# A change to a kernel

A Trainium2 kernel in raw Bass. Each change is traced through the code before it is run; then its result is given, and at the end why.

## The inputs

From the reference program:

~~~python
kernel_name = 'mk_decoder_preln_d1_seqx_r8_d9ac2f'
~~~

The reference program's inputs, by name, type and shape:

~~~text
x: float32 [1, 1024, 128]
ctx_768: float32 [1, 6404, 96]
L0_attn_Wqvk: float32 [128, 384]
L0_attn_Wo: float32 [128, 128]
L0_xattn_Wq: float32 [128, 128]
L0_xattn_bq: float32 [128]
L0_xattn_Wk: float32 [96, 128]
L0_xattn_bk: float32 [128]
L0_xattn_Wv: float32 [96, 128]
L0_xattn_bv: float32 [128]
L0_xattn_Wo: float32 [128, 128]
L0_xattn_bo: float32 [128]
L0_ffn_router_w: float32 [128, 8]
L0_ffn_router_b: float32 [8]
L0_ffn_W1: float32 [8, 128, 512]
L0_ffn_b1: float32 [8, 512]
L0_ffn_W2: float32 [8, 512, 128]
L0_ffn_b2: float32 [8, 128]
~~~

## The kernel

This version passes the check below. Parts that the changes do not touch are left out, as marked.

~~~python
from contextlib import ExitStack
import concourse.bass as bass
from concourse import mybir
F32 = mybir.dt.float32
F32R = mybir.dt.float32r
BF16 = mybir.dt.bfloat16
I32 = mybir.dt.int32
U32 = mybir.dt.uint32
ACT = mybir.ActivationFunctionType
ALU = mybir.AluOpType
AX = mybir.AxisListType
SEQ, D = 1024, 128
H = 16
HD = D // H
KV, C = 6404, 96
P = 128
NBLK = SEQ // P
HALF = 512
NHALF = SEQ // HALF
KT = KV // P
TAIL = KV - KT * P
QUADS, LANES = 4, 4
ROWS = 32
COPIES = 4
PARTS = 2
Q_SIGNS = (-1.0, 1.0, -1.0, 1.0)
K_SIGNS = (-1.0, -1.0, 1.0, 1.0)
# ... lines 28 to 33 stand in the diff
MASKED = -1e30
# ... lines 35 to 38 left out
SIDE_BANK = 6
OUT_BANK = 7
SLOTS = 15
FFN_RING = 4
HID_BANKS = 3
CHAIN_BANK = 3
LAG = 2
CHUNK = 4
KRING = 3
CT_RING = 4
NCHUNK = -(-KV // (CHUNK * P))
PIECES = ((0, 13), (13, 26), (26, 38), (38, 50))
PIECE = 13 * P
PIECE_RING = 5
K_SELF = PIECE_RING * PIECE - QUADS * SEQ
K_SELF_PIECE = K_SELF // PIECE
LOADS = NHALF * QUADS * len(PIECES)
# ... lines 56 to 99 left out
PLANS = (self_plan(), cross_plan())
SELF_GROUPS, NEXT_SLOT = score_groups(((len(PLANS[0][0]), (3, 3)),), 0)
BESIDE = 198
# ... lines 103 to 109 stand in the diff
def n_groups(ph):
    return len(GROUPS[ph])
def place(ph, at):
    first, _, psum, slot = GROUPS[ph][GROUP_OF[ph][at]]
# ... lines 114 to 130 left out
    first, w, _, _ = GROUPS[0][group]
    blocks = sorted((col, place(0, at)[1]) for at in range(first, first + w)
                    for _, t, half, q0, n, col in PLANS[0][0][at][1] if half * HALF + q0 == t * P)
# ... lines 134 to 150 left out
PROJ_AT, ROWS_AT, PLAIN_AT = 13, 19, 22
TAIL_AT = (10, 37)
NORMS_AT, COLUMNS_AT = 42, 45
# ... lines 154 to 163 stand in the diff
    last = max(i for i, (_, ((g, t, half, *_),)) in enumerate(PLANS[1][0]) if load_of(half, g, t) == load)
    return GROUP_OF[1][last] + 1
def decoder_layer(nc, x, ctx, wqvk, wo_s, wq, bq, wk, bk, wv, bv, wo_x, bo, rw, rb, w1, b1, w2, b2, out):
    stack = ExitStack()
    with stack:
        def sb(name, shape, dt=F32):
            return stack.enter_context(nc.sbuf_tensor(name, shape, dt))
        def sem(name):
            return stack.enter_context(nc.semaphore(name))
        x_sb = sb("x_sb", [P, NBLK, D])
        xn = sb("xn", [P, NBLK, D])
        xnT = sb("xnT", [P, SEQ])
        attnT = sb("attnT", [P, SEQ])
        heads = sb("heads", [P, SEQ // 32, QUADS, HD])
        ctx_region = sb("ctx_region", [P, KT * C])
        ctx_sb = ctx_region[:, :].rearrange("p (t c) -> p t c", c=C)
        w2_sb = ctx_region[:, 0:E * NF * D].rearrange("p (e f d) -> p e f d", e=E, f=NF)
        ctail = sb("ctail", [TAIL, C])
        w1_region = sb("w1_region", [P, E * FF])
        ctxT = w1_region[0:C + 1, 0:CT_RING * CHUNK * P].rearrange("p (r c) -> p r c", r=CT_RING)
        w1_sb = w1_region[:, :].rearrange("p (e f) -> p e f", e=E)
        ctailT = sb("ctailT", [C + 1, H, TAIL])
        kparts_bc = sb("kparts_bc", [P, 2, PARTS, CHUNK * P])
# ... lines 187 to 189 left out
        v_self = sb("v_self", [P, H, NBLK, VC])
        v_gen = sb("v_gen", [P, KT + 1, VC])
        k_ring = sb("k_ring", [P, PIECE_RING * PIECE], F32R)
        k_self = k_ring[:, K_SELF:].rearrange("p (g c) -> p g c", g=QUADS)
        q_all = sb("q_all", [P, QUADS, SEQ], F32R)
        q_gen = sb("q_gen", [ROWS, P], F32R)
        k_gen = (k_ring[0:ROWS, K_SELF:K_SELF + SEQ], k_ring[0:ROWS, 0:KV])
# ... lines 197 to 202 stand in the diff
        wqvk_sb = sb("wqvk_sb", [D, 3 * D])
        wos_sb = sb("wos_sb", [D, D])
        wq_sb = sb("wq_sb", [D, D])
        w_quads = sb("w_quads", [D, 3, QUADS, LANES, COPIES, HD])
        wk_sb = sb("wk_sb", [C + 1, D])
        wv_sb = sb("wv_sb", [C + 1, D])
        wox_sb = sb("wox_sb", [D, D])
        bq_sb = sb("bq_sb", [D, 1])
        bq_quads = sb("bq_quads", [P, QUADS])
# ... lines 212 to 215 left out
        b1_sb = sb("b1_sb", [P, E * NF])
        b2_sb = sb("b2_sb", [E, D])
        b2T_sb = sb("b2T_sb", [D, E])
        ident = sb("ident", [P, P])
        causal = sb("causal", [P, P])
# ... lines 221 to 223 left out
        row_no = sb("row_no", [P, 1], I32)
# ... lines 225 to 231 stand in the diff
        rstd = sb("rstd", [P, NBLK])
        newton = sb("newton", [P, NBLK])
        rden = sb("rden", [P, NHALF, HALF // 32])
# ... lines 235 to 238 left out
            [:, after_squares:after_squares + PARTS * CHUNK * P].rearrange("p (i c) -> p i c", i=PARTS)
# ... lines 240 to 246 stand in the diff
        uneven = sb("uneven", [P, NCHUNK])
# ... lines 248 to 256 left out
        top_at = sb("top_at", [P, NBLK, 8], U32)
        top_f = sb("top_f", [P, NBLK, 2])
        gates = sb("gates", [P, NBLK, 2])
        gap = sb("gap", [P, NBLK])
        gap_exp = sb("gap_exp", [P, NBLK])
        expert_no = sb("expert_no", [P, NBLK, E])
# ... lines 263 to 268 stand in the diff
        psum = stack.enter_context(nc.psum_tensor("psum", [P, 8, HALF], F32))
        def bank(b):
            return psum[:, b, :]
        ks_dram = nc.dram_tensor("ks_parts", (H * ROWS, SEQ), F32).ap()
# ... lines 273 to 290 stand in the diff
            s[name] = sem(name)
        L = []
        for phase in ("self", "cross"):
# ... lines 294 to 302 stand in the diff
        tiles_of = (NBLK, KT)
        def verdict_of(eng, ph):
            eng.wait_ge(s["bounded_made"], ph + 1)
# ... lines 306 to 311 stand in the diff
        @block.sync
        def _(sp):
# ... lines 314 to 370 left out
                sp.sem_inc(G[ph]["stored"], 16)
# ... lines 372 to 395 left out
                sp.wait_ge(L[0]["qk_done"], n_groups(0))
            def load_general_self():
# ... lines 398 to 400 left out
                sp.wait_ge(G[0]["parts"], 32)
# ... lines 402 to 405 left out
            sp.wait_ge(s["tail_done"], 1)
# ... lines 407 to 412 stand in the diff
                    load_piece(load)
            early = [load for load in range(PIECE_RING, LOADS) if piece_scored(load - PIECE_RING) <= PART_AT]
            load_pieces(early)
            def load_general_cross():
                sp.wait_ge(L[1]["qk_done"], PART_AT + 2)
# ... lines 418 to 420 left out
                store_parts(1, qc_dram, q_all[:, :, :])
# ... lines 422 to 439 stand in the diff
                sp.dma_start(out_v[:, 4 * hf:4 * hf + 4, :], result[:, 4 * hf:4 * hf + 4, :]).then_inc(s["out_stored"], 16)
            sp.wait_ge(s["out_stored"], 16 * NHALF)
        @block.gpsimd
        def _(pool):
            made = {}
            def after(ins, what="pool_step"):
                made[what] = made.get(what, 0) + 1
                ins.then_inc(s[what], 1)
                pool.wait_ge(s[what], made[what])
# ... lines 449 to 458 left out
            after(pool.affine_select(out=causal[:, :], in_=causal[:, :], compare_op=ALU.is_ge, fill=0.0, base=0,
                               pattern=[[1, P]], channel_multiplier=-1), "consts_made")
            for t, width, n in ((head_rows, HD, H), (tail_rows, TAIL, H), (lane_rows, ROWS, LANES)):
                after(pool.memset(t[:, :], 1.0))
                after(pool.affine_select(out=t[:, :], in_=t[:, :], compare_op=ALU.is_ge, fill=0.0, base=0,
                                         pattern=[[-width, n]], channel_multiplier=1))
                after(pool.affine_select(out=t[:, :], in_=t[:, :], compare_op=ALU.is_ge, fill=0.0, base=width - 1,
# ... lines 466 to 471 stand in the diff
            n_v = (NBLK, KT + 1)
            def nothing_to_load():
                pool.nop()
            def load_v_general(ph):
                if ph == 0:
                    pool.memset(mask_wide, 0.0).then_inc(G[0]["tail"], 1)
                    pool.wait_ge(G[0]["tail"], 1)
                    pool.affine_select(out=mask_wide, in_=mask_wide, compare_op=ALU.is_ge, fill=MASKED, base=SEQ - P,
                                       pattern=[[-1, 2 * SEQ - P]], channel_multiplier=1).then_inc(G[0]["mask"], 1)
                    pool.wait_ge(G[0]["mask"], 1)
                with pool.Fori(0, H) as h:
                    pool.wait_ge(G[ph]["round"], h * NBLK + 1)
                    pool.tensor_copy(v_gen[:, 0:n_v[ph], :],
                                     v_all[ph][:, bass.ds(h, 1), :, :].rearrange("p a t c -> p (a t) c"))\
                        .then_inc(G[ph]["v"], 1)
                pool.wait_ge(G[ph]["round"], H * NBLK + 1)
# ... lines 488 to 497 stand in the diff
                act.activation(dst, src, ACT.Copy).then_inc(done, n)
            def norm_transposed(hf, sem, n):
                act.wait_ge(s["normT_ps"], n)
                evac(xnT[:, hf * HALF:(hf + 1) * HALF], bank(hf), s[sem])
# ... lines 502 to 573 left out
            def general_exponentials(ph):
                nc_, keys = chunks_of[ph], keys_of[ph]
                with act.Fori(0, H) as h:
                    with act.Fori(0, NBLK) as b:
# ... lines 578 to 583 left out
                        for c in range(nc_):
# ... lines 585 to 592 left out
                            ins.then_inc(G[ph]["turned"], 1)
# ... lines 594 to 597 left out
            def general_cross():
                general_exponentials(1)
# ... lines 600 to 607 stand in the diff
                act.activation(hidden[:, n % FFN_RING, :], bank(n % HID_BANKS), ACT.Relu,
                               bias=b1_sb[:, e * NF + f:e * NF + f + 1]).then_inc(s["hid_relu"], 1)
# ... lines 610 to 612 left out
        def _(dve):
            made = {}
            def step(ins, what="dve_step"):
                made[what] = made.get(what, 0) + 1
                ins.then_inc(s[what], 1)
                dve.wait_ge(s[what], made[what])
# ... lines 619 to 641 left out
            dve.wait_ge(s["rows_made"], 1)
# ... lines 643 to 649 stand in the diff
                stats_of(hf)
            normalise_rows(0, NHALF)
# ... lines 652 to 718 left out
            def rows_turned(hf, base=2, src=SIDE_BANK):
                dve.wait_ge(s["normT_ps"], base + hf + 1)
                dve.tensor_copy(xnT[:, hf * HALF:(hf + 1) * HALF], bank(src)).then_inc(s["normT_done"], 1)
# ... lines 722 to 725 left out
            def query_parts(m):
# ... lines 727 to 729 left out
                step(dve.tensor_scalar(x_low, bank(SIDE_BANK), bq_quads[:, g:g + 1], low[:, 0:1], ALU.add, ALU.mult),
                     "qquad_step")
# ... lines 732 to 738 stand in the diff
                def unit(n):
                    g, hf, batches, _ = ends[n]
                    dve.wait_ge(L[ph]["pv_batches"], batches)
                    dve.transpose(turned[:, hf, :], bank(sum_bank(ph, hf, g))).then_inc(L[ph][f"turned{hf}"], 1)
                    kept[hf] += 1
                    dve.wait_ge(L[ph][f"turned{hf}"], kept[hf])
# ... lines 745 to 755 left out
                if ph == 0:
                    for group in range(n_groups(0)):
                        if group in MASKED_GROUPS:
                            dve.wait_ge(L[0]["exp_done"], group + 1)
                            for at, n_at, col in diagonals(group):
                                here = probs[:, at:at + n_at, col:col + P]
                                ins = dve.tensor_tensor(here, here, causal[:, :].unsqueeze(1).to_broadcast([P, n_at, P]),
                                                        ALU.mult)
                            ins.then_inc(L[0]["masked"], 1)
                        while n < len(ends) and ends[n][3] + 1 <= group:
                            unit(n)
                            n += 1
# ... lines 768 to 773 stand in the diff
                    n += 1
            def general_rows(ph):
# ... lines 776 to 790 left out
                with dve.Fori(0, H) as h:
                    with dve.Fori(0, NBLK) as b:
# ... lines 793 to 796 left out
                        for c in range(nc_):
# ... lines 798 to 800 left out
                            if ph == 0:
                                at = b * -P + ((NBLK - 1) * P + c * HALF)
                                ins = dve.scalar_tensor_tensor(raw(c, w), src, scale, mask_wide[:, bass.ds(at, w)],
# ... lines 804 to 830 left out
                        dve.tensor_scalar(neg_max[:, :], neg_max[:, :], -1.0, None, ALU.mult).then_inc(G[ph]["maxed"], 1)
# ... lines 832 to 851 left out
                    dve.sem_inc(G[ph]["mask"], 1)
# ... lines 853 to 899 left out
            def router_rows(hf, src):
                dve.wait_ge(s["router_ps"], hf + 1)
                step(dve.tensor_scalar(logitsT[:, hf * HALF:(hf + 1) * HALF], bank(src)[0:E, :], rb_sb[:, 0:1], None,
                                       ALU.add), "logitsT_done")
            def two_experts(hf, src):
                here = slice(4 * hf, 4 * hf + 4)
                dve.wait_ge(s["logits_ps"], hf + 1)
                step(dve.tensor_copy(logits[:, here, :], bank(src)[:, 0:4 * E].rearrange("p (b e) -> p b e", e=E)))
                for b in range(4 * hf, 4 * hf + 4):
                    ins = dve.max(top[:, b, :], logits[:, b, :])
                step(ins)
# ... lines 911 to 917 stand in the diff
                dve.wait_ge(s["gap_exp_done"], hf + 1)
                step(dve.tensor_scalar(gates[:, here, 1], gap_exp[:, here], 1.0, None, ALU.add))
# ... lines 920 to 928 stand in the diff
                dve.wait_ge(s["combineT_ps"], hf + 1)
                step(dve.tensor_copy(gatesT[:, hf, :], bank(src)[0:E, :]), "combineT_done")
            def first_half_routed():
# ... lines 932 to 935 left out
                two_experts(0, SIDE_BANK)
                two_gates(0)
# ... lines 938 to 944 stand in the diff
                made.update(before_cross)
                general_rows(1)
# ... lines 947 to 978 stand in the diff
            def transpose_norm(hf, n, dst):
                pe.wait_ge(s["norm_done"], n)
                for b in range(4 * hf, 4 * hf + 4):
                    mm = pe.transpose(bank(dst)[:, b % 4 * P:(b % 4 + 1) * P], xn[:, b, :], ident[:, :])
                mm.then_inc(s["normT_ps"], 1)
# ... lines 984 to 1162 left out
                pe.sem_inc(G[ph]["round"], 1)
# ... lines 1164 to 1222 left out
            def project_heads(base, hf, w_sb, dst):
                pe.wait_ge(s["attnT_done"], base + hf + 1)
                for b in range(4):
                    mm = pe.matmul(bank(dst)[:, b * D:(b + 1) * D], attnT[:, hf * HALF + b * P:hf * HALF + (b + 1) * P],
                                   w_sb[:, :], start=True, stop=True)
                mm.then_inc(s["proj_ps"], 1)
# ... lines 1229 to 1282 left out
            def route(hf, src):
                pe.wait_ge(s["normT_done"], 4 + hf + 1)
                pe.matmul(bank(src)[0:E, :], rw_sb[:, :], xnT[:, hf * HALF:(hf + 1) * HALF],
                          start=True, stop=True).then_inc(s["router_ps"], 1)
            def turn_logits(hf, src):
                pe.wait_ge(s["logitsT_done"], hf + 1)
                for b in range(4):
                    mm = pe.transpose(bank(src)[:, b * E:(b + 1) * E],
                                      logitsT[:, hf * HALF + b * P:hf * HALF + (b + 1) * P], ident[0:E, 0:E])
                mm.then_inc(s["logits_ps"], 1)
            def turn_gates(hf, src):
                pe.wait_ge(s["combine_done"], hf + 1)
                for b in range(4 * hf, 4 * hf + 4):
                    mm = pe.transpose(bank(src)[0:E, b % 4 * P:(b % 4 + 1) * P], combine[:, b, :], ident[:, :])
                mm.then_inc(s["combineT_ps"], 1)
            def turn_biases():
# ... lines 1299 to 1309 stand in the diff
                              start=False, stop=True)
                general(1)
                for group in sorted(first_routed):
                    first_routed[group]()
# ... lines 1314 to 1348 stand in the diff
                if n in second_routed:
                    second_routed[n]()
# ... lines 1351 to 1368 left out
~~~

## The check

Each version is built for the chip and then run in the instruction-level simulator with its race detector on. The run must end, and the outputs must be finite and agree with the reference within bounds. A version can fail by a data race, a semaphore race, a deadlock, NaN or inf, wrong values, a read of memory that it has not written, or a refusal by the build. The simulator fills memory that was never written with NaN and refuses most reads of bytes that still belong to an earlier tile.

## Change 1, to the kernel above

~~~diff
--- before.py
+++ after.py
@@ -28,6 +28,9 @@
 VC = HD + 1
 E, FF = 8, 512
 NF = FF // P
+BLOCKS = 2 * HALF // P + E - 1
+EARLY = 11
+LATE_BANKS = (2, 4, 5, 6)
 SELF_SCALE = float(D) ** -0.5
 CROSS_SCALE = float(HD) ** -0.5
 EPS = 1e-5
@@ -103,7 +106,7 @@
 FIRST_BANKS = QUADS * KT * LANES
 BESIDE_AGAIN = 36 * 3
 CROSS_GROUPS, _ = score_groups(((BESIDE, (3, 3)), (FIRST_BANKS - BESIDE, (4, 3)), (BESIDE_AGAIN, (3, 3)),
-                                (len(PLANS[1][0]) - FIRST_BANKS - BESIDE_AGAIN, (4, 3))), NEXT_SLOT)
+                                (len(PLANS[1][0]) - FIRST_BANKS - BESIDE_AGAIN, (3, 3))), NEXT_SLOT)
 GROUPS = (SELF_GROUPS, CROSS_GROUPS)
 GROUP_OF = [[n for n, (_, w, _, _) in enumerate(groups) for _ in range(w)] for groups in GROUPS]
 BATCH_LAG = (1, 0)
@@ -154,10 +157,19 @@
 CLEAR_AT = 52
 PART_AT = CLEAR_AT + 1
 SUMMED_AT = unit_ends(1)[QUADS - 1][3]
-PROJ2_AT, ROWS2_AT, ROUTER_AT, LOGITS_AT, GAP_AT, GATES_AT, BIAS_AT, CLEAR2_AT = (
-    SUMMED_AT + n for n in (3, 12, 14, 16, 21, 27, 29, 32))
+PROJ2_AT, ROWS2_AT, ROUTER_AT, LOGITS_AT, GAP_AT, GATES_AT, BIAS_AT = (
+    SUMMED_AT + n for n in (3, 12, 14, 16, 21, 27, 29))
 assert GROUPS[1][SUMMED_AT + 35][1] == 3
-PROJ3_AT, ROWS3_AT, ROUTER3_AT, LOGITS3_AT, GAP3_AT, GATES3_AT, OUT_AT = 2, 8, 11, 14, 18, 24, 45
+B2_AT, COUNT_AT, TURN_AT, HIDDEN_AT = (SUMMED_AT + n for n in (33, 37, 60, 78))
+BLOCK_STEP, OUTPUT_STEP = 16, 8
+ROUTER3_AT, LOGITS3_AT, GAP3_AT, GATES3_AT = 1, 3, 4, 7
+MEET_AT = 3
+BLOCK_STEPS = ([("biases", 0), ("counts", 0)] + [("turned", q) for q in range(-(-BLOCKS // 4))] +
+               [(what, j) for j in range(EARLY) for what in ("hidden", "output")] + [("hidden", EARLY)] +
+               [(what, j + n) for j in range(EARLY, BLOCKS - 1) for n, what in ((1, "hidden"), (0, "output"))] +
+               [("output", BLOCKS - 1)])
+def block_step(what, n=0):
+    return BLOCK_STEPS.index((what, n)) + 1
 def load_of(half, g, t):
     return (half * QUADS + g) * len(PIECES) + piece_of(t)
 def piece_scored(load):
@@ -197,6 +209,8 @@
         probs = sb("probs", [P, SLOTS, HALF])
         gate_rows = probs[:, FFN_RING:FFN_RING + E, :]
         hidden = probs[:, 0:FFN_RING, :]
+        q_space = q_all[:, :, 0:HALF].bitcast(F32)
+        k_space = k_ring[:, 2 * PIECE:2 * PIECE + 4 * HALF].bitcast(F32).rearrange("p (n c) -> p n c", c=HALF)
         ptail = sb("ptail", [P, SEQ])
         turned = sb("turned", [P, NHALF, HALF])
         high = turned
@@ -225,7 +239,8 @@
         row_bit = sb("row_bit", [P, 2], I32)
         low = sb("low", [P, 2])
         q_sign = sb("q_sign", [P, 1])
-        gatesT = kparts_bc[0:E, 0]
+        gatesT = w_quads[0:E, :, :, :, :, :].rearrange("p w g r j d -> p (w g r j d)")[:, 0:NHALF * HALF]\
+            .rearrange("p (h q) -> p h q", h=NHALF)
         stats = sb("stats", [P, NBLK, 6])
         mv = sb("mv", [P, NBLK, 2])
         var = sb("var", [P, NBLK])
@@ -240,7 +255,27 @@
         kparts = [kparts_a, kparts_bc[:, 0], kparts_bc[:, 1]]
         sq_x = kparts_bc[:, 0, 0, :].bitcast(BF16)
         x_high, x_plain, x_low = kparts_bc[:, 0, 1, :], kparts_bc[:, 1, 0, :], kparts_bc[:, 1, 1, :]
-        rest = x_low
+        blocks = kparts_bc[:, :, :, :].rearrange("p a i c -> p (a i c)").rearrange("p (j d) -> p j d", d=D)
+        v_space = v_self[:, :, :, :].rearrange("p h t v -> p (h t v)")
+        rest = v_space[:, 0:HALF]
+        ones = sb("ones", [P, P])
+        zeros = sb("zeros", [P, D])
+        below = sb("below", [P, E, E])
+        block_no = sb("block_no", [P, BLOCKS + 1])
+        one = sb("one", [P, 2, 4, E])
+        both = sb("both", [P, 5, E])
+        n_blocks = sb("n_blocks", [P, E], I32)
+        n_blocks_f = sb("n_blocks_f", [P, E])
+        begins = sb("begins", [P, E])
+        at_row = sb("at_row", [P, 4, E])
+        at_pick = sb("at_pick", [P, 2, 4, E])
+        slot_f = sb("slot_f", [P, 2, 4])
+        slots = sb("slots", [P, 2 * 4], U32)
+        expert_f = sb("expert_f", [P, BLOCKS + 1])
+        expert_at = sb("expert_at", [1, BLOCKS + 1], I32)
+        begun = sb("begun", [P, BLOCKS + 1, E])
+        b1_pick = v_space[:, HALF:HALF + (BLOCKS + 1) * NF * E].rearrange("p (j f e) -> p j f e", f=NF, e=E)
+        b1_blocks = sb("b1_blocks", [P, BLOCKS + 1, NF])
         norm_cols = sb("norm_cols", [P, 6])
         verdict = sb("verdict", [1, 6])
         bounded = sb("bounded", [1, 2], I32)
@@ -263,6 +298,8 @@
         pick = logits
         combine = top
         logitsT = attnT[0:E, :]
+        block_hidden = (ptail[:, 0:HALF], turned[:, 0, :])
+        got = (heads[:, 0:HALF // 32, :, :].rearrange("p c g d -> p (c g d)"), attnT[:, 0:HALF])
         yT = turned
         result = xn
         mask_wide = ptail[:, 0:SEQ - P // 2].bitcast(BF16)
@@ -273,18 +310,21 @@
         qs_dram = nc.dram_tensor("qs_parts", (H * ROWS, SEQ), F32).ap()
         kc_dram = nc.dram_tensor("kc_parts", (PARTS, D, KV), F32).ap()
         qc_dram = nc.dram_tensor("qc_parts", (H * ROWS, SEQ), F32).ap()
-        gates_dram = nc.dram_tensor("gate_rows", (NHALF, E, HALF), F32).ap()
+        gates_dram = nc.dram_tensor("gate_rows", (E, HALF), F32).ap()
+        xs_dram = nc.dram_tensor("block_rows", (BLOCKS * P, D), F32).ap()
+        ys_dram = nc.dram_tensor("block_outputs", (BLOCKS * P, D), F32).ap()
         heads_dram = nc.dram_tensor("heads_gen", (H, SEQ, HD), F32).ap()
         s = {}
         for name in (
             "x_loaded0 x_loaded1 wself_loaded ctx_loaded0 ctx_loaded1 ctx_loaded2 ctx_loaded3 wctx_loaded ctail_loaded wlate_loaded wffn_loaded "
-            "ident_made rows_made consts_made outs_cleared ones_made low_made bq_made dve_step wself_quads wcross_quads "
+            "ident_made rows_made consts_made outs_cleared ones_made dve_step wself_quads wcross_quads "
             "norm_done normT_ps normT_done qkself_ps qkquad_ps qkquad_high qkquad_split vself_ps vself_done "
             "ctxT_ps ctxT_done ctailT_done kctx_ps kctx_first kctx_split vctx_ps vctx_done tail_done ktail_loaded "
             "attnT_done proj_ps qcross_ps qquad_ps qquad_step qquad_split tail_ps tail_exp "
             "b_ps b_done router_ps logitsT_done logits_ps y_scaled gap_done gap_exp_done combine_done combineT_ps combineT_done "
             "gates_stored gate_rows0 gate_rows1 hid_ps hid_relu hid_used yT_done y_ps out_done out_stored "
             "sq_self norms_self sq_ctx norms_ctx sq_cross norms_cross cols_done colsT_ps bounded_made "
+            "block_ps block_done picked experts_made xs_cleared rows_moved weights0 weights1 weights2 weights3 "
             "pool_step kctx_stored0 kctx_stored1 kctx_stored2 ktail_made "
             "k_loaded0 k_loaded1 k_loaded2 k_loaded3 k_loaded4"
         ).split():
@@ -294,9 +334,10 @@
             L.append({n: sem(f"{phase}_{n}") for n in (
                 "qk_done exp_done masked pv_batches turned0 turned1 rden0 rden1 kept").split()})
         G = [{n: sem(f"general{ph}_{n}") for n in (
-            "parts kq q v mask round scored copied maxed exped tail turned_ps turned pv dve attn "
-            "uniform nan_ps stored heads step").split()} for ph in range(2)]
+            "parts kq q v mask round scored copied maxed exped tail turned_ps turned pv dve "
+            "uniform stored heads " + ("", "nan_ps step")[ph]).split()} for ph in range(2)]
         SC = [SELF_SCALE, CROSS_SCALE]
+        N_CONSTS = 1 + 3 + 2 + 4 + BLOCKS + 1 + E
         LATE = 7 + 2 * LANES + QUADS * LANES
         keys_of = (SEQ, KV)
         chunks_of = [-(-n // HALF) for n in keys_of]
@@ -306,6 +347,15 @@
             return eng.value_load(bounded[0:1, ph:ph + 1], min_val=0, max_val=1)
         def choose(eng, ph, fast, general):
             eng.cond(verdict_of(eng, ph), fast, general)
+        ROWS_PLACED = 16 * 2 * 4
+        ROWS_LOADED = ROWS_PLACED + 16
+        OUTPUTS_STORED = ROWS_LOADED + 16 * 3
+        OUTPUTS_BACK = OUTPUTS_STORED + 16 * 2 * 4
+        def weights_of(j):
+            if j < EARLY + 2:
+                return q_space[:, j % 2 * 2], q_space[:, j % 2 * 2 + 1], s[f"weights{j % 2}"], 32 * (j // 2 + 1)
+            n = j - EARLY - 2
+            return k_space[:, 2 * n], k_space[:, 2 * n + 1], s[f"weights{2 + n}"], 32
         def raw(c, w=HALF):
             return probs[:, c, 0:w]
         block = stack.enter_context(nc.Block())
@@ -407,6 +457,9 @@
             sp.wait_ge(s["vctx_done"], NCHUNK)
             sp.dma_start(w1_sb, w1.rearrange("e d f -> d e f")).then_inc(s["wffn_loaded"], 16)
             sp.dma_start(w2_sb, w2.rearrange("e (f p) d -> p e f d", p=P)).then_inc(s["wffn_loaded"], 16)
+            sp.wait_ge(s["consts_made"], N_CONSTS)
+            sp.dma_start(xs_dram.rearrange("(j p) d -> p j d", p=P), zeros[:, :].unsqueeze(1).to_broadcast([P, BLOCKS, D]))\
+                .then_inc(s["xs_cleared"], 16)
             def load_pieces(loads):
                 for load in loads:
                     sp.wait_ge(L[1]["qk_done"], piece_scored(load - PIECE_RING))
@@ -422,18 +475,14 @@
                 sp.wait_ge(G[1]["parts"], 16)
                 general_head_loop(1, kc_dram, qc_dram)
             choose(sp, 1, lambda: load_pieces(range(PIECE_RING + len(early), LOADS)), load_general_cross)
-            for hf in range(NHALF):
-                sp.wait_ge(s["combineT_done"], hf + 1)
-                sp.dma_start(gates_dram[hf], gatesT[:, hf, :]).then_inc(s["gates_stored"], 16)
-                sp.wait_ge(s["gates_stored"], 16 * (hf + 1))
-                for n in range(2):
-                    if hf == 0:
-                        sp.wait_ge(s["attnT_done"], 4)
-                    else:
-                        sp.wait_ge(s["y_scaled"], E // 2 * (n + 1))
-                    these = slice(E // 2 * n, E // 2 * (n + 1))
-                    sp.dma_start(gate_rows[:, these, :], gates_dram[hf, these, :].unsqueeze(0)
-                                 .to_broadcast([P, E // 2, HALF])).then_inc(s[f"gate_rows{n}"], 16)
+            sp.wait_ge(s["combineT_done"], 2)
+            sp.dma_start(gates_dram, gatesT[:, 1, :]).then_inc(s["gates_stored"], 16)
+            sp.wait_ge(s["gates_stored"], 16)
+            sp.wait_ge(s["attnT_done"], 4)
+            for n in range(2):
+                these = slice(E // 2 * n, E // 2 * (n + 1))
+                sp.dma_start(gate_rows[:, these, :], gates_dram[these, :].unsqueeze(0)
+                             .to_broadcast([P, E // 2, HALF])).then_inc(s[f"gate_rows{n}"], 16)
             out_v = out[0].rearrange("(b p) d -> p b d", p=P)
             for hf in range(NHALF):
                 sp.wait_ge(s["out_done"], hf + 1)
@@ -466,6 +515,14 @@
                                    pattern=[[width, n]], channel_multiplier=-1), "consts_made")
             after(pool.memset(share[:, :], 1.0 / KV), "consts_made")
             after(pool.memset(ktail_quads[:, :].bitcast(F32), 0.0), "consts_made")
+            after(pool.memset(ones[:, :], 1.0), "consts_made")
+            after(pool.memset(zeros[:, :], 0.0), "consts_made")
+            after(pool.memset(both[:, 4, :], 0.0), "consts_made")
+            after(pool.memset(below[:, :, :], 1.0))
+            after(pool.affine_select(out=below[:, :, :], in_=below[:, :, :], compare_op=ALU.is_ge, fill=0.0, base=-1,
+                                     pattern=[[1, E], [-1, E]], channel_multiplier=0), "consts_made")
+            for j in range(BLOCKS + 1):
+                after(pool.memset(block_no[:, j:j + 1], float(j)), "consts_made")
             for e in range(E):
                 after(pool.memset(expert_no[:, :, e], float(e)), "consts_made")
             v_all = (v_self, v_ctx)
@@ -488,10 +545,47 @@
                 pool.wait_ge(G[ph]["v"], H)
             pool.wait_ge(s["vself_done"], 2)
             choose(pool, 0, nothing_to_load, lambda: load_v_general(0))
+            def to_experts(fast):
+                pool.wait_ge(s["xs_cleared"], 16)
+                pool.wait_ge(s["block_done"], block_step("counts"))
+                for n in range(2 * 4):
+                    pool.indirect_dma_start(xs_dram[:, :], bass.IndirectOffsetOnAxis(slots[:, n:n + 1], 0),
+                                            xn[:, n % 4, :], None).then_inc(s["rows_moved"], 16)
+                pool.wait_ge(s["rows_moved"], ROWS_PLACED)
+                pool.dma_start(blocks[:, 0:BLOCKS, :], xs_dram.rearrange("(j p) d -> p j d", p=P))\
+                    .then_inc(s["rows_moved"], 16)
+                pool.wait_ge(s["rows_moved"], ROWS_LOADED)
+                pool.wait_ge(s["wffn_loaded"], 32)
+                pool.wait_ge(s["experts_made"], 1)
+                def store(first, n):
+                    pool.dma_start(ys_dram.rearrange("(j p) d -> p j d", p=P)[:, first:first + n, :],
+                                   blocks[:, first:first + n, :]).then_inc(s["rows_moved"], 16)
+                for j in range(BLOCKS):
+                    w1_at, w2_at, loaded, _ = weights_of(j)
+                    if 2 <= j < EARLY + 2:
+                        pool.wait_ge(s["block_ps"], block_step("output", j - 2))
+                    elif j == EARLY + 2 and fast:
+                        pool.wait_ge(L[1]["qk_done"], piece_scored(LOADS - len(PIECES)))
+                    e = pool.value_load(expert_at[0:1, j:j + 1], min_val=0, max_val=E - 1)
+                    pool.dma_start(w1_at, w1_region[:, bass.ds(e * FF, FF)]).then_inc(loaded, 16)
+                    pool.dma_start(w2_at, ctx_region[:, bass.ds(e * NF * D, NF * D)]).then_inc(loaded, 16)
+                    if j == EARLY - 1:
+                        pool.wait_ge(s["block_done"], block_step("output", EARLY - 4))
+                        store(0, EARLY - 3)
+                pool.wait_ge(s["block_done"], block_step("output", EARLY - 1))
+                store(EARLY - 3, 3)
+                pool.wait_ge(s["block_done"], block_step("output", BLOCKS - 1))
+                store(EARLY, BLOCKS - EARLY)
+                pool.wait_ge(s["rows_moved"], OUTPUTS_STORED)
+                for n in range(2 * 4):
+                    pool.indirect_dma_start(got[n // 4][:, n % 4 * D:(n % 4 + 1) * D], None, ys_dram[:, :],
+                                            bass.IndirectOffsetOnAxis(slots[:, n:n + 1], 0)).then_inc(s["rows_moved"], 16)
+            def general_cross():
+                load_v_general(1)
+                to_experts(False)
             pool.wait_ge(s["vctx_done"], NCHUNK)
             pool.wait_ge(s["tail_done"], 1)
-            choose(pool, 1, nothing_to_load, lambda: load_v_general(1))
-        N_CONSTS = 1 + 3 + 2 + E
+            choose(pool, 1, lambda: to_experts(True), general_cross)
         @block.scalar
         def _(act):
             def evac(dst, src, done, n=1):
@@ -600,8 +694,23 @@
                 gap_exponentials(0)
             choose(act, 1, lambda: exponentials(1, PART_AT, n_groups(1)), general_cross)
             act.wait_ge(s["b_done"], 1)
-            for n in range(NHALF * E * NF):
-                e, f = n // NF % E, n % NF
+            act.wait_ge(s["experts_made"], 2)
+            def late_relu(j):
+                act.wait_ge(s["block_ps"], block_step("hidden", j))
+                for f in range(NF):
+                    ins = act.activation(block_hidden[j % 2][:, f * P:(f + 1) * P], bank(j % 2)[:, f * P:(f + 1) * P],
+                                         ACT.Relu, bias=b1_blocks[:, j, f:f + 1])
+                ins.then_inc(s["block_done"], 1)
+            def late_output(j):
+                act.wait_ge(s["block_ps"], block_step("output", j))
+                evac(blocks[:, j, :], bank(LATE_BANKS[j - EARLY])[:, 0:D], s["block_done"])
+            late_relu(EARLY)
+            for j in range(EARLY + 1, BLOCKS):
+                late_relu(j)
+                late_output(j - 1)
+            late_output(BLOCKS - 1)
+            for n in range(E * NF):
+                e, f = n // NF, n % NF
                 act.wait_ge(s["hid_ps"], n + 1)
                 if n >= FFN_RING:
                     act.wait_ge(s["hid_used"], n - FFN_RING + 1)
@@ -643,7 +752,7 @@
             for n, bit in enumerate((3, 4)):
                 ins = dve.tensor_scalar(row_bit[:, n:n + 1], row_no[:, :], 1 << bit, bit, ALU.bitwise_and, ALU.logical_shift_right)
             step(ins)
-            step(dve.tensor_copy(low[:, :], row_bit[:, :]), "low_made")
+            step(dve.tensor_copy(low[:, :], row_bit[:, :]))
             step(dve.tensor_scalar(q_sign[:, :], low[:, 0:1], 2.0, -1.0, ALU.mult, ALU.add))
             for hf in range(NHALF):
                 dve.wait_ge(s[f"x_loaded{hf}"], 16)
@@ -732,7 +841,7 @@
                 step(dve.tensor_tensor(q_all[:, g, hf * HALF:(hf + 1) * HALF], x_low, x_high, ALU.subtract), "qquad_split")
             def signed_biases():
                 dve.wait_ge(s["wlate_loaded"], 16 * LATE)
-                step(dve.tensor_scalar(bq_quads[:, :], bq_quads[:, :], q_sign[:, 0:1], None, ALU.mult), "bq_made")
+                step(dve.tensor_scalar(bq_quads[:, :], bq_quads[:, :], q_sign[:, 0:1], None, ALU.mult), "dve_step")
             def normalise(ph, beside=None):
                 ends = unit_ends(ph)
                 kept = [0, 0]
@@ -768,6 +877,10 @@
                         if group in beside:
                             beside[group]()
                 while n < len(ends):
+                    if ph == 1 and n >= QUADS:
+                        for group in sorted(block_work):
+                            if ends[n - 1][3] <= group < ends[n][3]:
+                                block_work[group]()
                     unit(n)
                     if ph == 1 and n == QUADS - 1:
                         beside()
@@ -911,7 +1024,8 @@
                 for b in range(4 * hf, 4 * hf + 4):
                     ins = dve.max_index(top_at[:, b, :], top[:, b, :], logits[:, b, :])
                 step(ins)
-                dve.tensor_copy(top_f[:, here, :], top_at[:, here, 0:2])
+                step(dve.tensor_copy(top_f[:, here, :], top_at[:, here, 0:2]))
+                step(dve.tensor_scalar(top_f[:, here, :], top_f[:, here, :], float(E - 1), None, ALU.min))
                 dve.tensor_tensor(gap[:, here], top[:, here, 1], top[:, here, 0], ALU.subtract).then_inc(s["gap_done"], 1)
             def two_gates(hf):
                 here = slice(4 * hf, 4 * hf + 4)
@@ -920,9 +1034,9 @@
                 step(dve.reciprocal(gates[:, here, 0], gates[:, here, 1]))
                 step(dve.tensor_tensor(gates[:, here, 1], gap_exp[:, here], gates[:, here, 0], ALU.mult))
                 for k, dst in ((0, combine), (1, pick)):
-                    step(dve.tensor_tensor(dst[:, here, :], expert_no[:, here, :],
+                    step(dve.tensor_tensor(one[:, k, :, :], expert_no[:, here, :],
                                            top_f[:, here, k:k + 1].to_broadcast([P, 4, E]), ALU.is_equal))
-                    step(dve.tensor_tensor(dst[:, here, :], dst[:, here, :],
+                    step(dve.tensor_tensor(dst[:, here, :], one[:, k, :, :],
                                            gates[:, here, k:k + 1].to_broadcast([P, 4, E]), ALU.mult))
                 step(dve.tensor_tensor(combine[:, here, :], combine[:, here, :], pick[:, here, :], ALU.add), "combine_done")
             def gates_turned(hf, src):
@@ -938,7 +1052,56 @@
                 gates_turned(0, SIDE_BANK)
                 dve.wait_ge(s["b_ps"], 1)
                 dve.tensor_copy(b1_sb[:, :], bank(SIDE_BANK)[:, 0:E * NF])
-                dve.tensor_copy(b2T_sb[:, :], bank(SIDE_BANK)[:, E * NF:E * NF + E]).then_inc(s["b_done"], 1)
+                step(dve.tensor_copy(b2T_sb[:, :], bank(SIDE_BANK)[:, E * NF:E * NF + E]), "b_done")
+                step(dve.tensor_tensor(both[:, 0:4, :], one[:, 0, :, :], one[:, 1, :, :], ALU.add), "picked")
+                dve.wait_ge(s["block_ps"], block_step("biases"))
+                step(dve.tensor_tensor(x_sb[:, 0:4, :], bank(SIDE_BANK).rearrange("p (b d) -> p b d", d=D),
+                                       x_sb[:, 0:4, :], ALU.add), "block_done")
+                places_of_rows()
+            def places_of_rows():
+                dve.wait_ge(s["block_ps"], block_step("counts"))
+                counts = bank(SIDE_BANK)[:, 0:5 * E].rearrange("p (b e) -> p b e", e=E)
+                step(dve.tensor_scalar(n_blocks[:, :], counts[:, 4, :], float(P - 1), None, ALU.add))
+                step(dve.tensor_scalar(n_blocks[:, :], n_blocks[:, :], P.bit_length() - 1, None, ALU.logical_shift_right))
+                step(dve.tensor_copy(n_blocks_f[:, :], n_blocks[:, :]))
+                step(dve.tensor_tensor(begun[:, 0:E, :], below[:, :, :], n_blocks_f[:, :].unsqueeze(1).to_broadcast([P, E, E]),
+                                       ALU.mult))
+                step(dve.tensor_reduce(begins[:, :], begun[:, 0:E, :], AX.X, ALU.add))
+                step(dve.scalar_tensor_tensor(at_row[:, :, :], begins[:, :].unsqueeze(1).to_broadcast([P, 4, E]), float(P),
+                                              counts[:, 0:4, :], ALU.mult, ALU.add))
+                step(dve.tensor_tensor(at_pick[:, :, :, :], one[:, :, :, :],
+                                       at_row[:, :, :].unsqueeze(1).to_broadcast([P, 2, 4, E]), ALU.mult))
+                step(dve.tensor_reduce(slot_f[:, :, :], at_pick[:, :, :, :], AX.X, ALU.add))
+                step(dve.tensor_scalar(slots[:, :], slot_f[:, :, :].rearrange("p k b -> p (k b)"), -1.0, None, ALU.add),
+                     "block_done")
+                step(dve.tensor_tensor(begun[:, :, 0:E - 1], begins[:, 1:E].unsqueeze(1).to_broadcast([P, BLOCKS + 1, E - 1]),
+                                       block_no[:, :].unsqueeze(2).to_broadcast([P, BLOCKS + 1, E - 1]), ALU.is_le))
+                step(dve.tensor_reduce(expert_f[:, :], begun[:, :, 0:E - 1], AX.X, ALU.add))
+                step(dve.tensor_copy(expert_at[:, :], expert_f[0:1, :]), "experts_made")
+                step(dve.tensor_tensor(begun[:, :, :], expert_no[:, 0, :].unsqueeze(1).to_broadcast([P, BLOCKS + 1, E]),
+                                       expert_f[:, :].unsqueeze(2).to_broadcast([P, BLOCKS + 1, E]), ALU.is_equal))
+                step(dve.tensor_tensor(b1_pick, begun[:, :, :].unsqueeze(2).to_broadcast([P, BLOCKS + 1, NF, E]),
+                                       b1_sb[:, :].rearrange("p (e f) -> p f e", f=NF).unsqueeze(1)
+                                       .to_broadcast([P, BLOCKS + 1, NF, E]), ALU.mult))
+                step(dve.tensor_reduce(b1_blocks[:, :, :], b1_pick, AX.X, ALU.add), "experts_made")
+            def block_rows_turned(q):
+                dve.wait_ge(s["block_ps"], block_step("turned", q))
+                n = min(4, BLOCKS - 4 * q)
+                dve.tensor_copy(blocks[:, 4 * q:4 * q + n, :], bank(SIDE_BANK)[:, 0:n * D].rearrange("p (j d) -> p j d", d=D))\
+                    .then_inc(s["block_done"], 1)
+            def block_relu(j):
+                dve.wait_ge(s["block_ps"], block_step("hidden", j))
+                for f in range(NF):
+                    ins = dve.tensor_scalar(block_hidden[j % 2][:, f * P:(f + 1) * P], bank(SIDE_BANK)[:, f * P:(f + 1) * P],
+                                            b1_blocks[:, j, f:f + 1], 0.0, ALU.add, ALU.max)
+                ins.then_inc(s["block_done"], 1)
+            def block_output(j):
+                dve.wait_ge(s["block_ps"], block_step("output", j))
+                dve.tensor_copy(blocks[:, j, :], bank(SIDE_BANK)[:, 0:D]).then_inc(s["block_done"], 1)
+            block_work = {TURN_AT + 4 * q: (lambda q=q: block_rows_turned(q)) for q in range(-(-BLOCKS // 4))}
+            for j in range(EARLY):
+                block_work[HIDDEN_AT + BLOCK_STEP * j] = lambda j=j: block_relu(j)
+                block_work[HIDDEN_AT + BLOCK_STEP * j + OUTPUT_STEP] = lambda j=j: block_output(j)
             before_cross = dict(made)
             def general_cross():
                 made.clear()
@@ -947,32 +1110,41 @@
                 for hf in range(NHALF):
                     heads_turned(hf)
                 first_half_routed()
+                for group in sorted(block_work):
+                    block_work[group]()
             choose(dve, 1, lambda: normalise(1, first_half_routed), general_cross)
             def second_half_rows():
                 residual(2, 1, CHAIN_BANK)
                 normalise_rows(1)
-            second_half = {0: lambda: rows_turned(1, 4, CHAIN_BANK), 1: lambda: router_rows(1, CHAIN_BANK),
-                           2: lambda: two_experts(1, CHAIN_BANK), 4: lambda: two_gates(1),
-                           5: lambda: gates_turned(1, CHAIN_BANK)}
             def output(hf):
-                dve.wait_ge(s["y_ps"], hf + 1)
+                dve.wait_ge(s["y_ps"], 1)
                 dve.tensor_tensor(result[:, 4 * hf:4 * hf + 4, :], bank(CHAIN_BANK).rearrange("p (b d) -> p b d", d=D),
                                   x_sb[:, 4 * hf:4 * hf + 4, :], ALU.add).then_inc(s["out_done"], 1)
+            def first_half_together():
+                dve.wait_ge(s["rows_moved"], OUTPUTS_BACK)
+                of = [t.rearrange("p (b d) -> p b d", d=D) for t in got]
+                for k in range(2):
+                    ins = dve.tensor_tensor(of[k], of[k], gates[:, 0:4, k:k + 1].to_broadcast([P, 4, D]), ALU.mult)
+                step(ins)
+                step(dve.tensor_tensor(of[0], of[0], of[1], ALU.add))
+                step(dve.tensor_tensor(result[:, 0:4, :], of[0], x_sb[:, 0:4, :], ALU.add), "out_done")
             second_half_rows()
-            for m in range(NHALF * E):
-                hf, e = m // E, m % E
-                dve.wait_ge(s[f"gate_rows{e // (E // 2)}"], 16 * (hf + 1))
-                dve.wait_ge(s["hid_used"], (m + 1) * NF)
-                dst = yT[:, hf, :] if e == 0 else rest[:, :]
-                step(dve.scalar_tensor_tensor(dst, bank(6 + m % 2), b2T_sb[:, e:e + 1], gate_rows[:, e, :],
+            rows_turned(1, 4, CHAIN_BANK)
+            router_rows(1, CHAIN_BANK)
+            two_experts(1, CHAIN_BANK)
+            two_gates(1)
+            gates_turned(1, CHAIN_BANK)
+            for e in range(E):
+                dve.wait_ge(s[f"gate_rows{e // (E // 2)}"], 16)
+                dve.wait_ge(s["hid_used"], (e + 1) * NF)
+                dst = yT[:, 1, :] if e == 0 else rest[:, :]
+                step(dve.scalar_tensor_tensor(dst, bank(4 + e % 4), b2T_sb[:, e:e + 1], gate_rows[:, e, :],
                                               ALU.add, ALU.mult), "y_scaled")
                 if e > 0:
-                    step(dve.tensor_tensor(yT[:, hf, :], yT[:, hf, :], rest[:, :], ALU.add),
+                    step(dve.tensor_tensor(yT[:, 1, :], yT[:, 1, :], rest[:, :], ALU.add),
                          "yT_done" if e == E - 1 else "dve_step")
-                if m in second_half:
-                    second_half[m]()
-                if m == E + 2:
-                    output(0)
+                if e == MEET_AT:
+                    first_half_together()
             output(1)
         @block.tensor
         def _(pe):
@@ -1299,11 +1471,68 @@
                 pe.wait_ge(s["combineT_done"], 1)
                 pe.transpose(bank(SIDE_BANK)[:, 0:E * NF], b1_rows[:, :], ident[0:E * NF, 0:E * NF])
                 pe.transpose(bank(SIDE_BANK)[:, E * NF:E * NF + E], b2_sb[:, :], ident[0:E, 0:E]).then_inc(s["b_ps"], 1)
+            def output_biases():
+                pe.wait_ge(s["b_done"], 1)
+                pe.wait_ge(s["combineT_done"], 1)
+                for b in range(4):
+                    mm = pe.matmul(bank(SIDE_BANK)[:, b * D:(b + 1) * D], gatesT[:, 0, b * P:(b + 1) * P], b2_sb[:, :],
+                                   start=True, stop=True)
+                mm.then_inc(s["block_ps"], 1)
+            def count_rows():
+                pe.wait_ge(s["picked"], 1)
+                pe.wait_ge(s["block_done"], block_step("biases"))
+                pe.matmul(bank(SIDE_BANK)[:, 0:5 * E], causal[:, :], both[:, :, :].rearrange("p b e -> p (b e)"),
+                          start=True, stop=False)
+                for b in range(4):
+                    mm = pe.matmul(bank(SIDE_BANK)[:, (b + 1) * E:5 * E], ones[:, :],
+                                   both[:, b:b + 1, :].to_broadcast([P, 4 - b, E]), start=False, stop=(b == 3))
+                mm.then_inc(s["block_ps"], 1)
+            def turn_block_rows(q):
+                pe.wait_ge(s["rows_moved"], ROWS_LOADED)
+                if q:
+                    pe.wait_ge(s["block_done"], block_step("turned", q - 1))
+                for j in range(4 * q, min(4 * q + 4, BLOCKS)):
+                    mm = pe.transpose(bank(SIDE_BANK)[:, j % 4 * P:(j % 4 + 1) * P], blocks[:, j, :], ident[:, :])
+                mm.then_inc(s["block_ps"], 1)
+            def hidden_of_block(j, into):
+                w1_at, _, loaded, value = weights_of(j)
+                pe.wait_ge(loaded, value)
+                for f in range(NF):
+                    mm = pe.matmul(into[:, f * P:(f + 1) * P], w1_at[:, f * P:(f + 1) * P], blocks[:, j, :],
+                                   start=True, stop=True)
+                mm.then_inc(s["block_ps"], 1)
+            def output_of_block(j, into):
+                _, w2_at, _, _ = weights_of(j)
+                for f in range(NF):
+                    mm = pe.matmul(into, block_hidden[j % 2][:, f * P:(f + 1) * P], w2_at[:, f * D:(f + 1) * D],
+                                   start=(f == 0), stop=(f == NF - 1))
+                mm.then_inc(s["block_ps"], 1)
+            def early_hidden(j):
+                if j:
+                    pe.wait_ge(s["block_done"], block_step("output", j - 1))
+                else:
+                    pe.wait_ge(s["block_done"], block_step("turned", -(-BLOCKS // 4) - 1))
+                hidden_of_block(j, bank(SIDE_BANK))
+            def early_output(j):
+                pe.wait_ge(s["block_done"], block_step("hidden", j))
+                output_of_block(j, bank(SIDE_BANK)[:, 0:D])
+            def late_hidden(j):
+                if j - 2 >= EARLY:
+                    pe.wait_ge(s["block_done"], block_step("hidden", j - 2))
+                hidden_of_block(j, bank(j % 2))
+            def late_output(j):
+                pe.wait_ge(s["block_done"], block_step("hidden", j))
+                output_of_block(j, bank(LATE_BANKS[j - EARLY])[:, 0:D])
             first_routed = {PROJ2_AT: lambda: project_heads(2, 0, wox_sb, SIDE_BANK),
                             ROWS2_AT: lambda: transpose_norm(0, 5, SIDE_BANK),
                             ROUTER_AT: lambda: route(0, SIDE_BANK), LOGITS_AT: lambda: turn_logits(0, SIDE_BANK),
                             GATES_AT: lambda: turn_gates(0, SIDE_BANK), BIAS_AT: turn_biases,
-                            CLEAR2_AT: lambda: pe.wait_ge(s["b_done"], 1)}
+                            B2_AT: output_biases, COUNT_AT: count_rows}
+            for q in range(-(-BLOCKS // 4)):
+                first_routed[TURN_AT + 4 * q] = lambda q=q: turn_block_rows(q)
+            for j in range(EARLY):
+                first_routed[HIDDEN_AT + BLOCK_STEP * j] = lambda j=j: early_hidden(j)
+                first_routed[HIDDEN_AT + BLOCK_STEP * j + OUTPUT_STEP] = lambda j=j: early_output(j)
             def general_cross():
                 for r in range(LANES):
                     pe.matmul(bank(OUT_BANK)[ROWS * r:ROWS * r + VC, :], v_ctx[:, r, KT, :], ptail[:, 0:HALF],
@@ -1314,35 +1543,40 @@
             choose(pe, 1, lambda: attention(1, first_routed, PART_AT, n_groups(1)), general_cross)
             pe.wait_ge(s["wffn_loaded"], 32)
             pe.wait_ge(s["b_done"], 1)
+            pe.wait_ge(s["block_done"], block_step("output", EARLY - 1))
             def hidden_units(n):
-                hf, e, f = n // (E * NF), n // NF % E, n % NF
+                e, f = n // NF, n % NF
                 if n >= HID_BANKS:
                     pe.wait_ge(s["hid_relu"], n - HID_BANKS + 1)
-                pe.matmul(bank(n % HID_BANKS), w1_sb[:, e, f * P:(f + 1) * P], xnT[:, hf * HALF:(hf + 1) * HALF],
+                elif n == HID_BANKS - 1:
+                    pe.wait_ge(s["block_done"], block_step("output", BLOCKS - 1))
+                pe.matmul(bank(n % HID_BANKS), w1_sb[:, e, f * P:(f + 1) * P], xnT[:, HALF:2 * HALF],
                           start=True, stop=True).then_inc(s["hid_ps"], 1)
             def expert_output(n):
-                m, f = n // NF, n % NF
-                if f == 0:
-                    if m >= 2:
-                        pe.wait_ge(s["y_scaled"], m - 1)
-                    elif m == 1:
-                        pe.wait_ge(s["attnT_done"], 4)
+                e, f = n // NF, n % NF
+                if f == 0 and e >= 4:
+                    pe.wait_ge(s["y_scaled"], e - 3)
                 pe.wait_ge(s["hid_relu"], n + 1)
-                pe.matmul(bank(6 + m % 2), w2_sb[:, m % E, f, :], hidden[:, n % FFN_RING, :],
+                pe.matmul(bank(4 + e % 4), w2_sb[:, e, f, :], hidden[:, n % FFN_RING, :],
                           start=(f == 0), stop=(f == NF - 1)).then_inc(s["hid_used"], 1)
             def output(hf):
-                pe.wait_ge(s["yT_done"], hf + 1)
-                if hf:
-                    pe.wait_ge(s["out_done"], hf)
+                pe.wait_ge(s["yT_done"], 1)
                 for b in range(4):
                     mm = pe.transpose(bank(CHAIN_BANK)[:, b * P:(b + 1) * P], yT[:, hf, b * P:(b + 1) * P], ident[:, :])
                 mm.then_inc(s["y_ps"], 1)
-            second_routed = {PROJ3_AT: lambda: project_heads(2, 1, wox_sb, CHAIN_BANK),
-                             ROWS3_AT: lambda: transpose_norm(1, 6, CHAIN_BANK),
-                             ROUTER3_AT: lambda: route(1, CHAIN_BANK), LOGITS3_AT: lambda: turn_logits(1, CHAIN_BANK),
-                             GATES3_AT: lambda: turn_gates(1, CHAIN_BANK), OUT_AT: lambda: output(0)}
-            for n in range(NHALF * E * NF + LAG):
-                if n < NHALF * E * NF:
+            late_hidden(EARLY)
+            for j in range(EARLY + 1, BLOCKS):
+                late_hidden(j)
+                late_output(j - 1)
+                if j == EARLY + 1:
+                    project_heads(2, 1, wox_sb, CHAIN_BANK)
+            late_output(BLOCKS - 1)
+            transpose_norm(1, 6, CHAIN_BANK)
+            pe.wait_ge(s["normT_done"], 4 + NHALF)
+            second_routed = {ROUTER3_AT: lambda: route(1, CHAIN_BANK), LOGITS3_AT: lambda: turn_logits(1, CHAIN_BANK),
+                             GATES3_AT: lambda: turn_gates(1, CHAIN_BANK)}
+            for n in range(E * NF + LAG):
+                if n < E * NF:
                     hidden_units(n)
                 if n >= LAG:
                     expert_output(n - LAG)
~~~

### Trace

1. Hunks in order.
- Constants: BLOCKS = 8+7 = 15, EARLY = 11, LATE_BANKS. The last cross score groups go from (4,3) to (3,3).
- Schedule constants and `BLOCK_STEPS`, which numbers `block_ps` and `block_done`.
- Aliases: `q_space`, `k_space`, `gatesT` in `w_quads`, `blocks` over `kparts_bc`, `rest` and `b1_pick` in `v_self`, `block_hidden`, `got`.
- New small tensors, two DRAM scratch tensors, and semaphores (ten added, six dropped).
- SP: clears `xs_dram` and loads gate rows for one half only.
- Pool: constants, then `to_experts` (scatter, weight loads, stores, gather).
- ACT: late relus and outputs, then E*NF relus.
- DVE: row places, block work, and the merge of half 0.
- PE: biases, counts, turns, early and late blocks, and dense experts for half 1 on banks 4..7.

2. Shapes of the aliases.
- `kparts_bc` holds 2·2·512 = 2048 floats, which is 16 blocks, and 15 are used.
- `v_self` holds 16·8·9 = 1152 floats. `rest` takes 0:512 and `b1_pick` takes 512 + 16·4·8, ending at 1024.
- `w_quads` holds 1536 floats and `gatesT` takes 1024.
- `k_space` spans 3328..5376, inside ring slots 2 and 3.
- `got[0]` is 16·4·8 = 512, which is half 0 of `heads`.
All fit.

3. Constants count. Pool increments `consts_made` 1+3+2, then ones, zeros, both and below (4), then block_no 16, then E. That equals `N_CONSTS` = 34. SP waits for it before reading `zeros`.

4. Does the row placement compute the right slots?
- `causal` is 1 where column >= partition, so its transpose product is an inclusive count.
- The b-th `ones` matmul adds block b to columns (b+1)·E:5E. Its bits were set by the start=True matmul over 0:5E, so it accumulates.
- `both[:, 4]` is zero, so column block 4 is the total.
- (count+127)>>7 gives the blocks per expert. The sum is at most 8+7 = 15.
- `below` keeps e-e'-1 >= 0, the exclusive prefix.
- Slot = begins·128 + count - 1, unique for each (token, choice), so no scatter index repeats.
- `begins[1:] <= j`, summed, gives the expert. Empty experts are skipped and unused blocks get 7, in range of `value_load`.

5. Do `block_ps` and `block_done` agree with `BLOCK_STEPS`?
- biases 1, counts 2, turned 3..6, hidden 0 = 7, output 0 = 8, output 10 = 28, hidden 11 = 29, hidden 12 = 30, output 11 = 31, hidden 13 = 32, output 14 = 36.
- PE runs late_hidden(11), late_hidden(12), late_output(11), ..., late_output(14), the same order. ACT does likewise.
- DVE increments to 28. ACT could mix in early, but PE has `pe.wait_ge(s["block_done"], block_step("output", EARLY - 1))` before late_hidden(11), and ACT waits for `block_ps` 29. No wait can be met by the wrong increment.
- The general branch resets `made` from `before_cross`, so its step values 1 and 2 match too.

6. Does the group count hold the early work? Cross has about 1600 items. The first 800 take 66 + 172 groups and the rest about 267, so near 505. The last key is SUMMED_AT+78+160+8 = SUMMED_AT+246, and SUMMED_AT lies near 240. Both PE and the DVE ranges `ends[n-1][3] <= group < ends[n][3]` reach it. Keys +29, +33, +37, +60..72 and +78 on do not collide. With (3,3) the scores keep to banks 0..5, which leaves SIDE_BANK 6 free for the block work.

7. Could DVE and PE wait on each other? DVE does block work below ends[n] before unit(n). PE has passed those groups before finishing that unit's batches. PE's block waits refer only to earlier block work. Pool at j = 10 waits for output 8 on PE, then output 7 on DVE. At j = 13 it waits for `qk_done`, which needs no later Pool result. No cycle appears.

8. Weight buffers.
- j = 0 and 1 use `q_space`, half 0 of the queries, whose last scores precede SUMMED_AT.
- j = 2 waits for `block_ps` output 0 before overwriting. j = 12 waits for output 10.
- Values are 32·(j//2+1): j = 11 needs 192 on weights1, j = 12 needs 224 on weights0. Two full DMAs of 16 each back every 32, and the next pair starts only after the previous reader.
- For j = 13, ring slot 2 last holds load 27 and slot 3 load 28. `piece_scored(LOADS - 4)` is load 28, so both are read. The general branch has passed the `round` wait.

9. Scatter, load and gather. Pool waits for `xs_cleared` and counts, scatters eight times, and waits for 128 before the reload. PE waits for 144. The stores bring 192, and the gather waits for exactly that. The Trainium skill's "DMA: Bandwidth & Descriptors" says a dependent DMA needs the earlier one's completion semaphore, not the same queue; each dependent pair has such a wait. Only scattered rows are gathered, so every one was stored. `result[:, 0:4]` aliases `xn`, but it is written after OUTPUTS_BACK, past all scatter reads.

10. `block_hidden` is ptail 0:512 and turned half 0; second-half units write turned[:, 1]. relu(13) overwrites what output 11 read. ACT waits for `block_ps` 32, past 31, which closes it.

11. Late banks.
- Hidden 11..14 use banks 1, 0, 1, 0. late_hidden(13) waits for relu 11.
- Outputs use 2, 4, 5, 6. The dense phase writes bank 0 at n = 0 after late_output(14) waited for relu 14, and bank 1 after relu 13. At n = 2 it waits for output 14 before bank 2. expert_output starts at n = 2, after that wait, so banks 4, 5 and 6 are read out.
- Bank 7 at e = 3 lost its `attnT_done` wait, but `project_heads(2, 1, ...)` already waits for 4 on PE.
- e = 4 waits for `y_scaled` 1, the reader of bank 4.
The Trainium skill's "PSUM — Partial Sum Buffer" makes a collision a matter of bank × quadrant, and each bank hand-over has a wait.

12. Chain bank 3: projection, residual read, norm_done 6, turn, normT_done 6, route at n = 1, logits at 3, gates at 7. ACT's half-1 exponential, apparently at GAP3_AT = 4, stands in a left-out line. PE reaches n = 7 needing relu 5, which ACT gives after that point; DVE needs only logits from n = 3. The chain resolves.

13. `first_half_together` multiplies `of[0]` and `of[1]` with one step after the second; DVE is strict FIFO, so the first has finished by then. `out_done` becomes 1, then 2. x_sb already holds the gated b2 terms, and b1 comes from `b1_blocks`, one-hot over (j, f, e). Half 1 keeps b2T in its scale step.

14. Left open: SBUF grows by about 3.5 KiB and the total cannot be formed from the printed lines. Pool's fifteen `value_load`s per branch need registers whose number the Trainium skill does not state.

15. Weighing: no step reached a fault. The riskiest new access is the dense phase writing banks 2 and 4..6 after ACT's late evacuations. It is closed by `pe.wait_ge(s["block_done"], block_step("output", BLOCKS - 1))` at n = 2. The forecast is a pass, with a build refusal over space or registers as the remaining doubt.

Verdict before the run: it passes the check (chance of passing: 77 in 100).

### Result

The version passed the check. It also gave the right result on a Trainium2 chip.

## Why change 1 passed

A near version failed with a data race:

~~~text
PsumBankConflict: PSUM bank conflict (core 0): Activation READ(psum) and the earlier PE WRITE(psum) both use PSUM bank 2, partitions 0-31, and nothing orders them: the earlier instruction is PE instruction #4037 and engine Activation is only synchronized with PE instructions through #4027.
Prior Instruction I-11091 :  PE Matmult out=[dt.float32@psum_set+1152:[[4096, 128], [1, 128]]] in=[dt.float32@q_all_set+1152:[[4096, 128], [1, 128]], dt.float32@ptail_set+128:[[1024, 128], [1, 128]]] start_tensor_calc=False stop_tensor_calc=False tile_size=(128, 128) tile_position=(0, 0) 
[cut]
~~~

From that version to this one:

~~~diff
--- before.py
+++ after.py
@@ -31,4 +31,5 @@
 BLOCKS = 2 * HALF // P + E - 1
 EARLY = 11
+LATE_BANKS = (2, 4, 5, 6)
 SELF_SCALE = float(D) ** -0.5
 CROSS_SCALE = float(HD) ** -0.5
@@ -703,5 +704,5 @@
             def late_output(j):
                 act.wait_ge(s["block_ps"], block_step("output", j))
-                evac(blocks[:, j, :], bank(2)[:, (j - EARLY) * D:(j - EARLY + 1) * D], s["block_done"])
+                evac(blocks[:, j, :], bank(LATE_BANKS[j - EARLY])[:, 0:D], s["block_done"])
             late_relu(EARLY)
             for j in range(EARLY + 1, BLOCKS):
@@ -1522,5 +1523,5 @@
             def late_output(j):
                 pe.wait_ge(s["block_done"], block_step("hidden", j))
-                output_of_block(j, bank(2)[:, (j - EARLY) * D:(j - EARLY + 1) * D])
+                output_of_block(j, bank(LATE_BANKS[j - EARLY])[:, 0:D])
             first_routed = {PROJ2_AT: lambda: project_heads(2, 0, wox_sb, SIDE_BANK),
                             ROWS2_AT: lambda: transpose_norm(0, 5, SIDE_BANK),
~~~

The place most easily broken is the late pipeline. ACT evacuates output j-1 only after the relu of block j, while PE goes on as soon as that relu is done. PE's `late_output(12)` waits for `block_step("hidden", 12)` = 30. ACT's evacuation of output 11 makes 31, so nothing orders that read before PE's matmuls for output 12.

`LATE_BANKS = (2, 4, 5, 6)` keeps this harmless, since the read and the next write are in different banks.

The near version put all four outputs in bank 2, at columns `(j - EARLY) * D`. Its message names an ACT read and a PE write in bank 2. Offset 1152 is bank 2, column 128, so output 12; `ptail_set+128` and the start/stop flags fit f = 1. After the last matmul of output 11 (#4027) come four of `project_heads`, four of hidden 13 and two of output 12, giving #4037. The reader is then ACT's evacuation of output 11 (inferred, as the read is not printed).

The deciding rule is in the PSUM skill page and the message: two engines conflict on a bank × 32-partition quadrant, disjoint columns included. Reuse by the dense phase is closed by `pe.wait_ge(s["block_done"], block_step("output", BLOCKS - 1))` at n = 2.

The trace in hindsight. The forecast was right. Step 11 decided it: it lists the separate banks and the waits before the dense phase. It never tests output j against ACT's read of output j-1, the pair that makes the separate banks necessary, so "each bank hand-over has a wait" misses that here no wait exists and none is needed.

Step 14 is false: "grows by about 3.5 KiB"; the new `sb` tensors sum to 3,200 bytes per partition, 3.125 KiB. Its doubts over space and registers are settled by the build.

Steps 6 and 7 rest on left-out plans and `unit_ends`, and step 12 on ACT's left-out gap line. The entry of banks 0 and 1 from attention, by `late_hidden(12)` and `late_hidden(11)`, also rests on left-out waits. Banks 2, 4 and 5 are entered only after ACT's relu of the same block, which follows ACT's attention exponentials in its program order.

To carry over. When PE output is pipelined against an evacuation by another engine, compare PE's wait value with the increment of the previous evacuation. If it is lower and nothing else orders them, the two outputs need different PSUM banks (or quadrants) or a wait for that evacuation, since disjoint columns of one bank still conflict.
